# A change to a kernel

A Trainium2 kernel in raw Bass. Each change is traced through the code before it is run; then its result is given, and at the end why.

## The inputs

From the reference program:

~~~python
kernel_name = 'mk_adaln_ffn_d2_seqx_r4_6b02e6'
~~~

The reference program's inputs, by name, type and shape:

~~~text
x: float32 [32, 64, 512]
itok_B_0_7: int32 [32]
itok_Bx257_0_4111: int32 [32, 257]
itok_B_37_3939: int32 [32]
L0_cond_weights: float32 [8, 64, 64]
L0_ffn_gate_w: float32 [1408, 512]
L0_ffn_up_w: float32 [1408, 512]
L0_ffn_down_w: float32 [512, 1408]
L0_ffn_gate_s: float32 [1408]
L0_ffn_up_s: float32 [1408]
L0_ffn_down_s: float32 [512]
L1_cond_Wq: float32 [512, 512]
L1_cond_Wk: float32 [256, 512]
L1_cond_Wv: float32 [256, 512]
L1_cond_Wo: float32 [512, 512]
L1_cond_q_norm_scale: float32 [64]
L1_cond_k_norm_scale: float32 [64]
L1_cond_k_blocks: float32 [4112, 4, 16, 64]
L1_cond_v_blocks: float32 [4112, 4, 16, 64]
L1_ffn_gate_w: float32 [8, 512]
L1_ffn_W: float32 [512, 512]
L1_ffn_atoms: float32 [64, 4096]
L1_ffn_expert_atom_weights: float32 [8, 64]
L1_ffn_importance: float32 [8, 4096]
L1_ffn_mask_idx: int32 [4096]
~~~

## The kernel

This version passes the check below. Parts that the changes do not touch are left out, as marked.

~~~python
from contextlib import ExitStack
import numpy as np
import concourse.bass as bass
from concourse import mybir
F32 = mybir.dt.float32
F32R = mybir.dt.float32r
I32 = mybir.dt.int32
ALU = mybir.AluOpType
ACT = mybir.ActivationFunctionType
AX = mybir.AxisListType.X
P = 128
B, C, T = 32, 64, 512
TOK = B * C
KT = T // P
NSUB = 8
INTER = 1408
IT = INTER // P
GROUPS = 4
GT = TOK // GROUPS
TPG = GT // P
SPG = B // GROUPS
PAIRS = B // 2
H, G, HD = 8, 4, 64
HALF = HD // 2
NQK = H + G
BLOCK, WINDOW, NBLK = 16, 256, 257
POOL_ROWS = 16 * NBLK * BLOCK
KEYS = WINDOW + C
KCH = (128, 128, 64)
NCH = len(KCH)
SLOTS = 21
SEG = 5
NSEG = B * SEG
SCALE = 256.0 ** -0.5
EPS = 1e-6
E, A, NS = 8, 64, 4096
SCH = NS // P
TBL = T * T
KEY = float(POOL_ROWS + 1)
SKIP = float(1 << 20)
MASKED = -1.0e30
TWO_PI = 2 * np.pi
# ... lines 43 to 45 left out
MAGIC = 1.5 * 2.0**23
PI_IN = 3.1415925
class Count:
    def __init__(self, start=0):
        self.n = start
    def next(self):
        self.n += 1
        return self.n
def kernel_body(nc, x, kv_lens, subjects, tables, cond_w, gate_t, up_t, down_t, gate_s, up_s, down_s,
                          wqkv_t, wo_t, q_norm, k_norm, kv_cache, inv_freq, route_t, w_t, atoms, expert_atom,
                          importance, mask_col, mask_row, out, dbg=None):
    q_dram = nc.dram_tensor("q_dram", (TOK, T), F32, kind="Internal").ap()
    kv_dram = nc.dram_tensor("kv_dram", (TOK, T), F32, kind="Internal").ap()
    x1_dram = nc.dram_tensor("x1_dram", (TOK, T), F32, kind="Internal").ap()
    table_dram = nc.dram_tensor("table_dram", (TBL + P, E), F32, kind="Internal").ap()
    sbuf_map = [(nc.sbuf_base + 31) // 32 * 32]
    def place(name, shape, dt=F32):
        off = sbuf_map[0]
        sbuf_map[0] = off + (int(np.prod(shape[1:])) * 4 + 31) // 32 * 32
        return nc.alloc_sbuf_tensor_at(name, list(shape), dt, offset=off)
    with ExitStack() as ctx:
        def sem(name):
            return ctx.enter_context(nc.semaphore(name))
        def psum(name, shape):
            return ctx.enter_context(nc.psum_tensor(name, shape, F32))
        ident = place("ident", (P, P))
# ... lines 72 to 76 left out
        before = place("before", (P, E, E))
# ... lines 78 to 87 left out
        us = place("us", (P, IT))
# ... lines 89 to 99 left out
        RCOLS = T // 4
# ... lines 101 to 153 left out
        hdn = place("hdn", (P, 2, GT))
        hdn_hi = place("hdn_hi", (P, 3, GT))
        hdn_lo = place("hdn_lo", (P, 3, GT))
        silu = place("silu", (P, 2, GT))
# ... lines 158 to 162 left out
        KCOLS = 4
        own_v = place("own_v", (P, KCOLS, NSEG))
        own_m = place("own_m", (P, KCOLS, NSEG))
        GCOLS = B * NCH // (GROUPS - 1)
# ... lines 167 to 205 left out
        EARLY = KT // 2
# ... lines 207 to 212 left out
        EPIECE = T // 4
        EPIECES = T // EPIECE
# ... lines 215 to 224 left out
        o_sb = place("o_sb", (P, 2, G * HD))
# ... lines 226 to 242 left out
        PIECE = T // 8
        PIECES = T // PIECE
        STAGES = 4
# ... lines 246 to 258 left out
        oT = place("oT", (P, 2, 2, 2, C))
# ... lines 260 to 266 left out
        def bk(n):
            return bank[n // 2][:, n % 2, :]
# ... lines 269 to 272 left out
        TABLE_INIT = 16 * (T // RCOLS * KT + 1)
# ... lines 274 to 300 left out
        cw_loaded = sem("cw_loaded")
        def load_blocks(eng, first, end, loaded):
            with eng.Fori(first, end) as b:
                q = eng.snap(eng.value_load(kv_i[0:1, bass.ds(b, 1)], min_val=0, max_val=(NBLK - 1) * BLOCK - C - 1) >> 4)
                slot = eng.snap((q >= 16) * (q - 16)).with_bounds(min_val=0, max_val=NBLK - SLOTS)
                eng.dma_start(tb_i[:, bass.ds(b, 1), :],
                              tables[bass.ds(b * NBLK + slot, SLOTS)].rearrange("(a n) -> a n", a=1).to_broadcast([P, SLOTS])).then_inc(loaded, 16)
        def load_x(eng, g):
            eng.dma_start(xc[:, :, :], x[bass.ds(g * GT, GT), :].rearrange("(k p) t -> p k t", p=P)).then_inc(xc_loaded, 16)
            for s in range(SPG):
                r = eng.value_load(subj[0:1, bass.ds(g * SPG + s, 1)], min_val=0, max_val=NSUB - 1)
                half = s % 2 * C
                eng.dma_start(cw[half:half + C, s // 2, half:half + C], cond_w[bass.ds(r, 1), :, :].rearrange("a c d -> (a c) d")).then_inc(cw_loaded, 16)
        with nc.Block() as block:
# ... lines 315 to 336 left out
            def _(pool):
                pool.memset(cw[:, :, :], 0.0).then_inc(cw_zero, 1)
                pool.memset(ident[:, :], 0.0).then_inc(ident_ready, 1)
                pool.memset(lowtri[:, :], 1.0).then_inc(ident_ready, 1)
                pool.memset(zero8[:, :], 0.0)
# ... lines 342 to 366 left out
            def _(act):
# ... lines 368 to 373 left out
                act.dma_start(gs[:, :], gate_s).then_inc(weights_loaded, 16)
                act.dma_start(us[:, :], up_s).then_inc(weights_loaded, 16)
                act.dma_start(route_w[:, :, :], route_t.rearrange("(k p) n -> p k n", p=P)).then_inc(weights_loaded, 16)
                act.activation(sig[:, :, :], sig[:, :, :], ACT.Sigmoid).then_inc(sig_ready, 1)
# ... lines 378 to 387 left out
            def _(pe):
                pe.wait_ge(ident_ready, 6)
                pe.wait_ge(eaw_norm, 1)
                pe.transpose(bk(0)[0:A, 0:E], eaw[:, :], ident[0:E, 0:E]).then_inc(eaw_T, 1)
                pe.wait_ge(eaw_Tsb, 1)
                for s in range(SCH):
# ... lines 394 to 520 left out
        WEIGHTS = 16 * 5
# ... lines 522 to 526 left out
        silu_ready = sem("silu_ready")
        hdn_ready = sem("hdn_ready")
        hdn_hi_ready = sem("hdn_hi_ready")
        hdn_split = sem("hdn_split")
        down_ps = sem("down_ps")
        DOWNS = IT - 1 + TPG
# ... lines 533 to 547 left out
        OWN = GCOLS // KCOLS
        OWN_STEPS = 5 + 7 * OWN
        DSTEPS = 52 + OWN_STEPS
        index_step = sem("index_step")
        def each_group(eng, group):
            with eng.Fori(0, GROUPS - 1) as g:
                group(g, False)
            group(GROUPS - 1, True)
# ... lines 556 to 564 left out
        def copy_idx(pool, u, p):
            cols = bass.ds(p * (2 * NCH), 2 * NCH)
            pool.tensor_copy(idx_c[u][:, :], own_cache[:, cols]).then_inc(idx_copied, 1)
            pool.tensor_copy(idx_n[u][:, :], own_new[:, cols]).then_inc(idx_copied, 1)
        def gather_cache(pool, u):
            for b in range(2):
                for c in range(2):
                    pool.indirect_dma_start(kv_t[u][b][:, c, :], None, kv_cache,
                                            bass.IndirectOffsetOnAxis(idx_c[u][:, b * NCH + c:b * NCH + c + 1], 0),
                                            bounds_check=POOL_ROWS - 1, oob_is_err=False).then_inc(kv_gathered[u], 16)
        def gather_new(pool, u):
            for b in range(2):
                for c, rows in enumerate(KCH):
                    pool.indirect_dma_start(kv_t[u][b][0:rows, c, :], None, kv_dram,
                                            bass.IndirectOffsetOnAxis(idx_n[u][0:rows, b * NCH + c:b * NCH + c + 1], 0),
                                            bounds_check=TOK - 1, oob_is_err=False).then_inc(kv_gathered[u], 16)
        with nc.Block() as block:
            @block.sync
            def _(sp):
# ... lines 584 to 588 left out
                def load_piece(piece):
                    k, r = piece // EPIECES, piece % EPIECES
                    sp.dma_start(early_stage[:, piece % 4, :, :], table_dram[k * P * T:(k + 1) * P * T, :].rearrange(
                        "(p r) e -> p r e", p=P)[:, r * EPIECE:(r + 1) * EPIECE, :]).then_inc(early_loaded[piece % 4], 16)
                def load_xr(g):
                    sp.dma_start(xr[:, :, :], x[bass.ds(g * GT, GT), :].rearrange("(k p) t -> p k t", p=P)).then_inc(xr_loaded, 16)
                def group(g, last):
                    def store_x1(j):
                        sp.wait_ge(res_ready, g * TPG + j + 1)
                        sp.dma_start(x1_dram[bass.ds(g * GT + j * P, P), :], x1[:, j, :]).then_inc(x1_stored[j], 16)
                    def store_qkv(j):
                        sp.wait_ge(qk_ready, g * TPG + j + 3)
                        sp.dma_start(q_dram[bass.ds(g * GT + j * P, P), :], q_out[:, j % 2, :]).then_inc(q_stored[j % 2], 16)
                        sp.dma_start(kv_dram[bass.ds(g * GT + j * P, P), :], kv_out[:, j % 2, :]).then_inc(kv_stored[j % 2], 16)
                    if not last:
                        sp.wait_ge(proj_ps, g * KT + KT)
                        load_x(sp, g + 1)
                    if last:
                        sp.wait_ge(entry_added, 16 * SCH)
                        sp.wait_ge(down_ps, GROUPS * DOWNS)
                        for piece in range(4):
                            load_piece(piece)
                    for j in range(TPG):
                        store_x1(j)
                    if not last:
                        load_xr(g + 1)
                    if last:
                        for piece in range(4, EARLY * EPIECES):
                            sp.wait_ge(early_ready, piece - 3)
                            load_piece(piece)
                    for j in range(TPG):
                        store_qkv(j)
# ... lines 621 to 624 left out
                for s in q_stored + kv_stored:
                    sp.wait_ge(s, 16 * (GROUPS * TPG // 2) + 16)
            @block.tensor
            def _(pe):
                pe.wait_ge(weights_loaded, WEIGHTS)
                def project(g):
                    pe.wait_ge(xc_loaded, g * 16 + 16)
                    pe.wait_ge(cw_loaded, g * (16 * SPG) + 16 * SPG)
                    for k in range(KT):
                        for j in range(TPG):
                            mm = pe.matmul(bk(k)[:, j * P:(j + 1) * P], xc[:, j, k * P:(k + 1) * P], cw[:, j, :],
                                           start=True, stop=True)
                        mm.then_inc(proj_ps, 1)
                def all_groups(form):
                    gate, up, down_rows = (gate_w, up_w, down_w) if form == F32R else (gate_raw, up_raw, down_raw)
                    def group(g, last):
                        def gate_up(i):
                            if i < 2:
                                pe.wait_ge(qkv_copied, g * TPG + i + 1)
                            else:
                                pe.wait_ge(hdn_ready, g * IT + i - 1)
                            if i == 0:
                                pe.wait_ge(h_ready, g * KT + KT)
                            for w, half in ((gate, 0), (up, 1)):
                                for k in range(KT):
                                    for n, part in enumerate((hT_hi, hT_lo)):
                                        mm = pe.matmul(bk(2 * (i % 2) + half), w[:, k, i * P:(i + 1) * P],
                                                       part[:, k, :].bitcast(form), start=(k == 0 and n == 0), stop=(k == KT - 1 and n == 1))
                            mm.then_inc(gu_ps, 1)
                        def down(i):
                            pe.wait_ge(hdn_split, g * IT + i + 1)
                            if i == 0:
                                pe.wait_ge(x1T_ready, g * TPG + 1)
                            for j in range(TPG):
                                for n, part in enumerate((hdn_hi, hdn_lo)):
                                    mm = pe.matmul(bk(4 + j), part[:, i % 3, j * P:(j + 1) * P].bitcast(form),
                                                   down_rows[:, i, :], start=(i == 0 and n == 0), stop=(i == IT - 1 and n == 1))
                                if i == IT - 1 or j == TPG - 1:
                                    mm.then_inc(down_ps, 1)
                        def turn(j):
                            pe.wait_ge(res_ready, g * TPG + j + 1)
                            for k in range(KT):
                                mm = pe.transpose(bk(4 + j)[:, k * P:(k + 1) * P], x1[:, j, k * P:(k + 1) * P], ident[:, :])
                            mm.then_inc(x1T_ps, 1)
                        def qkv(j):
                            pe.wait_ge(x1T_ready, g * TPG + j + 2)
                            if j >= 2:
                                pe.wait_ge(qkv_copied, g * TPG + j + 1)
                            elif not last:
                                pe.wait_ge(h_ready, (g + 1) * KT + 2 * j + 2)
                            for half in range(2):
                                for k in range(KT):
                                    mm = pe.matmul(bk(2 * (j % 2) + half), x1T[:, k, j * P:(j + 1) * P], wqkv[:, k, half * T:(half + 1) * T],
                                                   start=(k == 0), stop=(k == KT - 1))
                            mm.then_inc(qkv_ps, 1)
                        for i in range(IT):
                            gate_up(i)
                            if i >= 2:
                                down(i - 2)
                        down(IT - 2)
                        down(IT - 1)
                        if not last:
                            project(g + 1)
                        turn(0)
                        turn(1)
                        qkv(0)
                        turn(2)
                        qkv(1)
                        turn(3)
                        qkv(2)
                        qkv(3)
# ... lines 696 to 704 left out
            def _(act):
                act.sem_inc(x1T_ready, 1)
                act.sem_inc(qkv_copied, 2)
                def high_h(g, k):
                    act.wait_ge(proj_ps, g * KT + k + 1)
                    act.activation(hT_hi[:, k, :].bitcast(F32R), bk(k), ACT.Copy).then_inc(h_hi, 1)
                def group(g, last):
                    def high_hdn(i):
                        act.wait_ge(hdn_ready, g * IT + i + 1)
                        if i >= 3:
                            act.wait_ge(down_ps, g * DOWNS + i - 2)
                        act.activation(hdn_hi[:, i % 3, :].bitcast(F32R), hdn[:, i % 2, :], ACT.Copy).then_inc(hdn_hi_ready, 1)
                    for i in range(IT):
                        act.wait_ge(gu_ps, g * IT + i + 1)
                        act.activation(silu[:, i % 2, :], bk(2 * (i % 2)), ACT.Silu, scale=gs[:, i:i + 1]).then_inc(silu_ready, 1)
                        if i >= 1:
                            high_hdn(i - 1)
                    high_hdn(IT - 1)
                    def x1T_copy(j):
                        act.wait_ge(x1T_ps, g * TPG + j + 1)
                        act.activation(x1T[:, :, j * P:(j + 1) * P], bk(4 + j).rearrange("p (k n) -> p k n", n=P), ACT.Copy).then_inc(x1T_ready, 1)
                    def qkv_copy(j):
                        act.wait_ge(qkv_ps, g * TPG + j + 1)
                        act.wait_ge(qk_ready, g * TPG + j + 1)
                        act.wait_ge(kv_stored[j % 2], g * 32 + 16 * (j // 2) + 16)
                        act.activation(sq[:, :], bank[j % 2][:, :, :].rearrange("p a n -> p (a n)")[:, 0:NQK * HD], ACT.Square).then_inc(qkv_sq, 1)
                        act.activation(raw[:, j % 2, :], bank[j % 2][:, :, :].rearrange("p a n -> p (a n)")[:, 0:NQK * HD], ACT.Copy)
                        act.activation(kv_out[:, j % 2, G * HD:], bk(2 * (j % 2) + 1)[:, G * HD:], ACT.Copy).then_inc(qkv_copied, 1)
                    def roots(j):
                        act.wait_ge(std_arg, g * TPG + j + 1)
                        act.activation(ssum[:, 2, :], ssum[:, 1, :], ACT.Sqrt).then_inc(std_ready, 1)
                    def early_parts(n):
                        if last:
                            for piece in (2 * n, 2 * n + 1):
                                k, r = piece // EPIECES, piece % EPIECES
                                act.wait_ge(down_ps, GROUPS * DOWNS)
                                act.wait_ge(early_loaded[piece % 4], piece // 4 * 16 + 16)
                                act.activation(experts_hi[k][:, :, r * EPIECE:(r + 1) * EPIECE],
                                               early_stage[:, piece % 4, :, :].rearrange("p r e -> p e r"), ACT.Copy).then_inc(early_hi, 1)
                    if not last:
                        high_h(g + 1, 0)
                        high_h(g + 1, 1)
                    x1T_copy(0)
                    if not last:
                        high_h(g + 1, 2)
                        high_h(g + 1, 3)
                    x1T_copy(1)
                    early_parts(0)
                    qkv_copy(0)
                    x1T_copy(2)
                    roots(0)
                    early_parts(1)
                    qkv_copy(1)
                    x1T_copy(3)
                    roots(1)
                    early_parts(2)
                    qkv_copy(2)
                    roots(2)
                    early_parts(3)
                    qkv_copy(3)
                    roots(3)
# ... lines 766 to 769 left out
            def _(dve):
# ... lines 771 to 775 left out
                def istep(*ins):
                    for one in ins:
                        one.then_inc(index_step, 1)
                        m.next()
                    dve.wait_ge(index_step, m.n)
                def look_up(to, which):
                    istep(dve.tensor_tensor(oh[:, :, :], which.unsqueeze(2).to_broadcast([P, B, SLOTS]),
                                            io21[:, :].unsqueeze(1).to_broadcast([P, B, SLOTS]), ALU.is_equal))
                    istep(dve.tensor_tensor(oh[:, :, :], oh[:, :, :], tb_f[:, :, :], ALU.mult))
                    istep(dve.tensor_reduce(to, oh[:, :, :], AX, ALU.add))
                def slot_places():
                    istep(dve.tensor_scalar(slot0[:, :], kvq[:, :], float(WINDOW // BLOCK), 0.0, ALU.subtract, ALU.max),
                          dve.tensor_tensor(posk_i[:, :, :], kv_f[:, :].unsqueeze(2).to_broadcast([P, B, NCH]),
                                            jcol[:, :].unsqueeze(1).to_broadcast([P, B, NCH]), ALU.add))
                    istep(dve.tensor_scalar(posk_i[:, :, :], posk_i[:, :, :], 0.0, None, ALU.max))
                    istep(dve.tensor_scalar(slot_i[:, :, :], posk_i[:, :, :], 4, None, ALU.arith_shift_right),
                          dve.tensor_scalar(off_i[:, :, :], posk_i[:, :, :], 15, None, ALU.bitwise_and))
                    istep(dve.tensor_copy(rel[:, :, :], slot_i[:, :, :]),
                          dve.tensor_copy(off_f[:, :, :], off_i[:, :, :]),
                          dve.tensor_copy(tb_f[:, :, :], tb_i[:, :, :]))
                    istep(dve.tensor_tensor(rel[:, :, :], rel[:, :, :], slot0[:, :].unsqueeze(2).to_broadcast([P, B, NCH]), ALU.subtract))
                def slot_rows():
                    istep(dve.scalar_tensor_tensor(out=key_addr[:, :].rearrange("p (b c) -> p b c", c=NCH), in0=kblk[:, :, :],
                                                   scalar=float(BLOCK), in1=off_f[:, :, :], op0=ALU.mult, op1=ALU.add))
                def segment(i):
                    istep(dve.scalar_tensor_tensor(out=seg_rel[:, :], in0=kvq[:, :], scalar=float(i), in1=slot0[:, :],
                                                   op0=ALU.add, op1=ALU.subtract),
                          dve.tensor_scalar(seg_t[:, :, i], kvr[:, :], -1.0, float(BLOCK * i), ALU.mult, ALU.add),
                          dve.tensor_scalar(seg_hi[:, :, i], kvr[:, :], -1.0, float(BLOCK * (i + 1)), ALU.mult, ALU.add))
                    look_up(seg_start[:, :, i], seg_rel[:, :])
                def segment_rows():
                    istep(dve.tensor_scalar(seg_t[:, :, :], seg_t[:, :, :], 0.0, None, ALU.max),
                          dve.tensor_scalar(seg_hi[:, :, :], seg_hi[:, :, :], float(C), None, ALU.min),
                          dve.tensor_scalar(seg_start[:, :, :], seg_start[:, :, :], float(BLOCK), None, ALU.mult))
                    number = bbase[:, :].unsqueeze(2).to_broadcast([P, B, SEG])
                    istep(dve.tensor_tensor(seg_lo[:, :, :], seg_t[:, :, :], number, ALU.add),
                          dve.tensor_tensor(seg_len[:, :, :], seg_hi[:, :, :], seg_t[:, :, :], ALU.subtract),
                          dve.tensor_tensor(seg_start[:, :, 0], seg_start[:, :, 0], kvr[:, :], ALU.add))
                    istep(dve.scalar_tensor_tensor(out=seg_key[:, :, :], in0=seg_lo[:, :, :], scalar=KEY, in1=seg_start[:, :, :],
                                                   op0=ALU.add, op1=ALU.subtract))
                def index_work(i):
                    if i == 1:
                        slot_places()
                    elif 2 <= i < 2 + NCH:
                        look_up(kblk[:, :, i - 2], rel[:, :, i - 2])
                    elif i >= 2 + NCH and i - 2 - NCH < SEG:
                        if i == 2 + NCH:
                            slot_rows()
                        segment(i - 2 - NCH)
                    elif i == IT - 1:
                        segment_rows()
                def low_h(g, k):
                    dve.wait_ge(h_hi, g * KT + k + 1)
                    dve.tensor_tensor(hT_lo[:, k, :].bitcast(F32R), bk(k), hT_hi[:, k, :], ALU.subtract).then_inc(h_ready, 1)
                def group(g, last, first=False):
                    n = Count()
                    def owners(c):
                        full = [P, KCOLS, NSEG]
                        flat = lambda t: t[:, :, :].rearrange("p b i -> p (b i)")
                        wide = lambda t: flat(t).unsqueeze(1).to_broadcast(full)
                        addr = key_addr[:, bass.ds((g - 1) * GCOLS + c * KCOLS, KCOLS)]
                        if c >= 1:
                            dve.wait_ge(d0, g * DSTEPS + n.n)
                        dve.tensor_tensor(own_v[:, :, :], addr.unsqueeze(2).to_broadcast(full), wide(seg_start), ALU.subtract).then_inc(d0, 1)
                        dve.wait_ge(d0, g * DSTEPS + n.next())
                        dve.tensor_tensor(own_m[:, :, :], own_v[:, :, :], wide(seg_len), ALU.is_lt).then_inc(d0, 1)
                        dve.wait_ge(d0, g * DSTEPS + n.next())
                        dve.scalar_tensor_tensor(out=own_m[:, :, :], in0=own_v[:, :, :], scalar=0.0, in1=own_m[:, :, :],
                                                 op0=ALU.is_ge, op1=ALU.mult).then_inc(d0, 1)
                        dve.wait_ge(d0, g * DSTEPS + n.next())
                        dve.sem_inc(own_gate, 1)
                        for k in range(KCOLS):
                            at = c * KCOLS + k
                            dve.tensor_tensor_reduce(own_v[:, k, :], own_m[:, k, :], flat(seg_key), 1.0, 0.0, ALU.mult, ALU.max,
                                                     found[:, at:at + 1]).then_inc(d0, 1)
                            n.next()
                    def own_rows():
                        cols = bass.ds((g - 1) * GCOLS, GCOLS)
                        addr = key_addr[:, cols]
                        dve.wait_ge(d0, g * DSTEPS + n.n)
                        dve.tensor_scalar(owned[:, :], found[:, :], 0.0, SKIP, ALU.is_gt, ALU.mult).then_inc(d0, 1)
                        dve.wait_ge(d0, g * DSTEPS + n.next())
                        dve.tensor_tensor(own_cache[:, cols], owned[:, :], addr, ALU.add).then_inc(d0, 1)
                        dve.tensor_scalar(found[:, :], found[:, :], SKIP - KEY - 1.0, None, ALU.add).then_inc(d0, 1)
                        n.next()
                        dve.wait_ge(d0, g * DSTEPS + n.next())
                        dve.tensor_tensor(found[:, :], found[:, :], owned[:, :], ALU.subtract).then_inc(d0, 1)
                        dve.wait_ge(d0, g * DSTEPS + n.next())
                        dve.tensor_tensor(own_new[:, cols], found[:, :], addr, ALU.add).then_inc(d0, 1)
                        dve.wait_ge(d0, g * DSTEPS + n.next())
                    def low_hdn(i):
                        dve.wait_ge(hdn_hi_ready, g * IT + i + 1)
                        dve.tensor_tensor(hdn_lo[:, i % 3, :].bitcast(F32R), hdn[:, i % 2, :], hdn_hi[:, i % 3, :],
                                          ALU.subtract).then_inc(hdn_split, 1)
                    for i in range(IT):
                        dve.wait_ge(silu_ready, g * IT + i + 1)
                        if i >= 2:
                            dve.wait_ge(hdn_split, g * IT + i - 1)
                        dve.scalar_tensor_tensor(out=hdn[:, i % 2, :], in0=bk(2 * (i % 2) + 1), scalar=us[:, i:i + 1], in1=silu[:, i % 2, :],
                                                 op0=ALU.mult, op1=ALU.mult).then_inc(hdn_ready, 1)
                        if i >= 1:
                            low_hdn(i - 1)
                        if first:
                            index_work(i)
                        elif 1 <= i <= OWN:
                            owners(i - 1)
                        elif i == OWN + 1:
                            own_rows()
                    low_hdn(IT - 1)
                    def residual(j):
                        dve.wait_ge(down_ps, g * DOWNS + IT + j)
                        if j == 0:
                            dve.wait_ge(xr_loaded, g * 16 + 16)
                        dve.wait_ge(x1_stored[j], g * 16 + 16)
                        dve.tensor_tensor(x1[:, j, :], bk(4 + j), dscale[:, :], ALU.mult).then_inc(d0, 1)
                        dve.wait_ge(d0, g * DSTEPS + n.next())
                        dve.tensor_tensor(x1[:, j, :], x1[:, j, :], xr[:, j, :], ALU.add).then_inc(res_ready, 1)
                    def rotate(j):
                        heads = raw[:, j % 2, :].rearrange("p (h d) -> p h d", d=HD)
                        wide = [P, NQK, HALF]
                        tile_cos = cos[:, bass.ds(g * TPG + j, 1), :].to_broadcast(wide)
                        tile_sin = sin[:, bass.ds(g * TPG + j, 1), :].to_broadcast(wide)
                        dve.wait_ge(qkv_sq, g * TPG + j + 1)
                        dve.tensor_reduce(ssum[:, 0, :], sq[:, :].rearrange("p (h d) -> p h d", d=HD), AX, ALU.add).then_inc(d0, 1)
                        dve.wait_ge(d0, g * DSTEPS + n.next())
                        dve.tensor_scalar(ssum[:, 1, :], ssum[:, 0, :], 1.0 / HD, EPS, ALU.mult, ALU.add).then_inc(std_arg, 1)
                        dve.wait_ge(qkv_copied, g * TPG + j + 3)
                        dve.tensor_tensor(heads, heads, nscale[:, :, :], ALU.mult).then_inc(d0, 1)
                        dve.wait_ge(d0, g * DSTEPS + n.next())
                        dve.wait_ge(std_ready, g * TPG + j + 1)
                        dve.reciprocal(ssum[:, 0, :], ssum[:, 2, :]).then_inc(d0, 1)
                        dve.wait_ge(d0, g * DSTEPS + n.next())
                        dve.tensor_tensor(heads, heads, ssum[:, 0, :].unsqueeze(2).to_broadcast([P, NQK, HD]), ALU.mult).then_inc(d0, 1)
                        dve.wait_ge(d0, g * DSTEPS + n.next())
                        x_lo, x_hi = heads[:, :, 0:HALF], heads[:, :, HALF:HD]
                        dve.wait_ge(q_stored[j % 2], g * 32 + 16 * (j // 2) + 16)
                        dve.wait_ge(kv_stored[j % 2], g * 32 + 16 * (j // 2) + 16)
                        for part, (first, second, op) in enumerate(((x_lo, x_hi, ALU.subtract), (x_hi, x_lo, ALU.add))):
                            dve.tensor_tensor(rot_a[:, :, :], first, tile_cos, ALU.mult).then_inc(d0, 1)
                            dve.tensor_tensor(rot_b[:, :, :], second, tile_sin, ALU.mult).then_inc(d0, 1)
                            n.next()
                            dve.wait_ge(d0, g * DSTEPS + n.next())
                            at = slice(part * HALF, (part + 1) * HALF)
                            dve.tensor_tensor(q_out[:, j % 2, :].rearrange("p (h d) -> p h d", d=HD)[:, :, at],
                                              rot_a[:, 0:H, :], rot_b[:, 0:H, :], op).then_inc(d0, 1)
                            last = dve.tensor_tensor(kv_out[:, j % 2, 0:G * HD].rearrange("p (h d) -> p h d", d=HD)[:, :, at],
                                                     rot_a[:, H:NQK, :], rot_b[:, H:NQK, :], op)
                            last.then_inc(d0, 1)
                            n.next()
                            dve.wait_ge(d0, g * DSTEPS + n.next())
                        dve.sem_inc(qk_ready, 1)
                    residual(0)
                    residual(1)
                    if not last:
                        low_h(g + 1, 0)
                        low_h(g + 1, 1)
                    residual(2)
                    if not last:
                        low_h(g + 1, 2)
                        low_h(g + 1, 3)
                    residual(3)
                    rotate(0)
                    rotate(1)
                    rotate(2)
                    rotate(3)
                    assert n.n == DSTEPS - (OWN_STEPS if first else 0), n.n
                    if first:
                        dve.sem_inc(d0, OWN_STEPS)
                for k in range(KT):
                    low_h(0, k)
                group(0, False, first=True)
                with dve.Fori(1, GROUPS - 1) as g:
                    group(g, False)
                group(GROUPS - 1, True)
            @block.gpsimd
            def _(pool):
                Q = T // RCOLS
                for c in range(KT):
                    for h in range(Q):
                        if Q * c + h >= 1:
                            pool.wait_ge(table_init, 16 * (Q * c + h))
                        part = wT_sb[:, c, h * RCOLS:(h + 1) * RCOLS]
                        pool.tensor_copy(wexp[:, :, :], part.unsqueeze(2).to_broadcast([P, RCOLS, E])).then_inc(wexp_full, 1)
                        pool.wait_ge(wexp_full, Q * c + h + 1)
                        pool.dma_start(table_dram[c * P * T:(c + 1) * P * T, :].rearrange("(p h r) e -> p h (r e)", p=P, h=Q)[:, h, :],
# ... lines 961 to 979 left out
                for piece in range(EARLY * EPIECES):
                    k, r = piece // EPIECES, piece % EPIECES
                    at = slice(r * EPIECE, (r + 1) * EPIECE)
                    pool.wait_ge(early_hi, piece + 1)
                    pool.tensor_tensor(experts_lo[k][:, :, at], early_stage[:, piece % 4, :, :].rearrange("p r e -> p e r"),
                                       experts_hi[k][:, :, at].bitcast(F32), ALU.subtract).then_inc(early_ready, 1)
        if dbg == 1:
            return locals()
# ... lines 988 to 1009 left out
        o_ps = sem("o_ps")
        o_ready = sem("o_ready")
        oT_ps = sem("oT_ps")
        oT_ready = sem("oT_ready")
        yT_ps = sem("yT_ps")
        yT_ready = sem("yT_ready")
        lg_ps = sem("lg_ps")
        lg_read = sem("lg_read")
        lg_negmax = sem("lg_negmax")
        lg_exp = sem("lg_exp")
# ... lines 1020 to 1025 left out
        ROUTE_STEPS = 11
        GATHERS = 16 * (4 + 2 * NCH)
        KBANKS = ((0, 1), (5, 7))
        def each_pair(eng, pair):
            pair(0, 0, None, (1, 1, 0))
            with eng.Fori(0, PAIRS // 2 - 1) as i:
                pair(i * 2 + 1, 1, i * 2, (i * 2 + 2, 0, i + 1))
                pair(i * 2 + 2, 0, i * 2 + 1, (i * 2 + 3, 1, i + 1))
            pair(PAIRS - 1, 1, PAIRS - 2, None)
        with nc.Block() as block:
# ... lines 1036 to 1061 left out
                def pair(p, u, use):
                    copy_idx(pool, u, p)
                    pool.wait_ge(idx_copied, p * 2 + 2)
                    pool.sem_inc(idx_taken, 1)
                    pool.wait_ge(o_ps, p * 2 + 2)
                    pool.sem_inc(idx_taken, 1)
                    gather_cache(pool, u)
                    pool.wait_ge(kv_gathered[u], use * GATHERS + 16 * 4)
                    pool.sem_inc(idx_taken, 1)
                    gather_new(pool, u)
                    pool.wait_ge(kv_gathered[u], use * GATHERS + GATHERS)
                    pool.sem_inc(idx_taken, 1)
# ... lines 1074 to 1078 left out
            def _(pe):
# ... lines 1080 to 1082 left out
                def mix_expert(m, e, tiles=range(KT)):
                    if 0 in tiles:
                        pe.wait_ge(mix_done, m * E + (e + 1))
                    for k in tiles:
                        for n, (y, w) in enumerate(((yT_hi, experts_hi), (yT_hi, experts_lo), (yT_lo, experts_hi))):
                            mm = pe.matmul(bk(5 + 2 * (e % 2)), y[:, k, :], w[k][:, e, :],
                                           start=(k == 0 and n == 0), stop=(k == KT - 1 and n == 2))
                    if KT - 1 in tiles:
                        mm.then_inc(mix_ps, 1)
                def logits(m):
                    for n, (y, r) in enumerate(((yT_hi, route_hi), (yT_hi, route_lo), (yT_lo, route_hi))):
                        if n != 1:
                            pe.wait_ge(yT_ready, m * 2 + (1 if n == 0 else 2))
                        for k in range(KT):
                            mm = pe.matmul(bk(3)[:, 0:E], y[:, k, :], r[:, k, :],
                                           start=(n == 0 and k == 0), stop=(n == 2 and k == KT - 1))
                    mm.then_inc(lg_ps, 1)
                def turn_k(pr, b):
                    p, u, use = pr
                    for gp in range(2):
                        for c, rows in enumerate(KCH):
                            mm = pe.transpose(bk(KBANKS[b][gp])[:, c * P:c * P + rows], kv_t[u][b][0:rows, c, gp * P:(gp + 1) * P],
                                              ident[0:rows, 0:rows])
                    mm.then_inc(kT_ps, 1)
                def turn_q(pr):
                    p, u, use = pr
                    pe.wait_ge(q_loaded[u], use * 16 + 16)
                    for k in range(KT):
                        mm = pe.transpose(bk(6)[:, k * P:(k + 1) * P], q_t[:, u, k * P:(k + 1) * P], ident[:, :])
                    mm.then_inc(qT_ps, 1)
                def pair(p, u, mix, nxt):
                    def score(s):
                        b, gp, g = s // 4, s // 2 % 2, s % 2
                        rows = slice(g * HD, (g + 1) * HD)
                        if s == 0:
# ... lines 1118 to 1122 left out
                        for n, (q, k) in enumerate(((qT_hi, kT_hi), (qT_hi, kT_lo), (qT_lo, kT_hi))):
                            mm = pe.matmul(bk(s % 2)[:, 0:KEYS], q[rows, gp, b, :, :].rearrange("p h t -> p (h t)"), k[rows, b, gp, :],
                                           start=(n == 0), stop=(n == 2))
                        mm.then_inc(score_ps, 1)
                    score(0)
                    for s in range(8):
                        if s < 7 and mix is not None:
                            score(s + 1)
                        if s == 0 and mix is not None:
                            logits(mix)
                            pe.wait_ge(kT_ready, p * 4 + 4)
                            mix_expert(mix, 0, range(KT // 2))
                        pe.wait_ge(prob_ready, p * 8 + (s + 1))
                        for c, rows in enumerate(KCH):
                            mm = pe.transpose(bk(4)[0:rows, c * P:(c + 1) * P], prob[:, s % 2, c * P:c * P + rows], ident[:, :])
                        mm.then_inc(pT_ps, 1)
                        if s < 7 and mix is None:
                            score(s + 1)
                        if mix is not None:
                            mix_expert(mix, s, range(KT // 2, KT) if s == 0 else range(KT))
                        pe.wait_ge(pT_ready, p * 8 + (s + 1))
                        b, g = s // 4, s % 4
                        for c, rows in enumerate(KCH):
                            mm = pe.matmul(bk(2 if b else 6)[:, g * HD:(g + 1) * HD], pT[0:rows, s % 2, c, :],
                                           kv_t[u][b][0:rows, c, (G + g) * HD:(G + g + 1) * HD], start=(c == 0), stop=(c == NCH - 1))
                        if g == 3:
                            mm.then_inc(o_ps, 1)
                    if nxt is not None:
                        pe.wait_ge(kv_gathered[nxt[1]], nxt[2] * GATHERS + GATHERS)
                        pe.wait_ge(sm_ready, p * 8 + 10)
                        turn_k(nxt, 0)
                    if mix is not None:
                        pe.wait_ge(lg_read, mix + 1)
                    pe.wait_ge(o_ready, p * 2 + 2)
                    for b in range(2):
                        for gp in range(2):
                            at = (2 * b + gp) * P
                            mm = pe.transpose(bk(3)[:, at:at + P], o_sb[:, b, gp * P:(gp + 1) * P], ident[:, :])
                    mm.then_inc(oT_ps, 1)
                    if nxt is not None:
                        turn_q(nxt)
                    if mix is None:
                        pe.wait_ge(wo_loaded, 16)
                    pe.wait_ge(oT_ready, p + 1)
                    for d in range(KT):
                        for k in range(KT):
                            mm = pe.matmul(bk(2)[:, d * P:(d + 1) * P], wo[:, k, d * P:(d + 1) * P],
                                           oT[:, :, k // 2, k % 2, :], start=(k == 0), stop=(k == KT - 1))
                    mm.then_inc(yT_ps, 1)
                    if nxt is not None:
                        if mix is not None:
                            pe.wait_ge(mix_done, mix * E + (E + 2))
                        turn_k(nxt, 1)
                    if mix is None:
                        pe.wait_ge(experts_ready, (KT - EARLY) * PIECES)
                pe.wait_ge(kv_gathered[0], GATHERS)
                turn_k((0, 0, 0), 0)
                turn_q((0, 0, 0))
                turn_k((0, 0, 0), 1)
                pe.wait_ge(route_split, 2)
                each_pair(pe, pair)
                logits(PAIRS - 1)
                for e in range(E):
                    mix_expert(PAIRS - 1, e)
            @block.scalar
            def _(act):
                for s in out_stored:
                    act.sem_inc(s, 16)
                def store(m, u):
                    act.wait_ge(mix_done, m * E + (E + 2))
                    act.dma_start(out[bass.ds(m * P, P), :], acc[:, u, :]).then_inc(out_stored[u], 16)
                def kT_copy(p, b):
                    act.wait_ge(kT_ps, p * 2 + (b + 1))
                    for gp in range(2):
                        act.activation(kT_hi[:, b, gp, :], bk(KBANKS[b][gp])[:, 0:KEYS], ACT.Copy).then_inc(kT_hi_ready, 1)
                def qT_copy(p):
                    act.wait_ge(qT_ps, p + 3)
                    for gp in range(2):
                        act.activation(qT_hi[:, gp, :, :, :].rearrange("p b h t -> p h b t"),
                                       bk(6)[:, gp * T // 2:(gp + 1) * T // 2].rearrange("p (h b t) -> p h b t", h=2, b=2),
                                       ACT.Copy).then_inc(qT_hi_ready, 1)
                def high_part(piece):
                    k, r = piece // PIECES, piece % PIECES
                    act.wait_ge(piece_loaded[piece % STAGES], piece // STAGES * 16 + 16)
                    act.activation(experts_hi[EARLY + k][:, :, r * PIECE:(r + 1) * PIECE],
                                   stage[:, piece % STAGES, :, :].rearrange("p r e -> p e r"), ACT.Copy).then_inc(piece_hi, 1)
                def route_exp(p):
                    act.wait_ge(lg_negmax, p + 1)
                    act.activation(rt[:, 2, :], lg[:, :], ACT.Exp, bias=rt[:, 1, 0:1]).then_inc(lg_exp, 1)
                def pair(p, u, mix, nxt):
                    def exponential(s):
                        act.wait_ge(nmx_ready, p * 8 + (s + 1))
                        act.activation(prob[:, s % 2, :], prob[:, s % 2, :], ACT.Exp, bias=nmx[:, s:s + 1], scale=SCALE,
                                       accum_out=rsum[:, s:s + 1]).then_inc(prob_ready, 1)
                    for s in range(8):
                        if s != 1 or mix is None:
                            exponential(s)
                        if s == 0 and mix is not None:
                            exponential(1)
                            route_exp(mix)
                        if mix is None:
                            high_part(2 * s)
                        act.wait_ge(pT_ps, p * 8 + (s + 3))
                        act.activation(pT[:, s % 2, 0:2, :], bk(4)[:, 0:2 * P].rearrange("p (c t) -> p c t", c=2), ACT.Copy)
                        act.activation(pT[0:C, s % 2, 2, :], bk(4)[0:C, 2 * P:3 * P], ACT.Copy).then_inc(pT_ready, 1)
                        if mix is None:
                            high_part(2 * s + 1)
                    act.wait_ge(oT_ps, p + 1)
                    act.activation(oT[:, :, :, :, :].rearrange("p b g h t -> p (b g h t)"), bk(3), ACT.Copy).then_inc(oT_ready, 1)
                    if nxt is not None:
                        kT_copy(nxt[0], 0)
                        qT_copy(nxt[0])
                    act.wait_ge(yT_ps, p + 1)
                    act.activation(yT_hi[:, :, :], bk(2).rearrange("p (k n) -> p k n", n=P), ACT.Copy).then_inc(yT_ready, 1)
                    if nxt is not None:
                        kT_copy(nxt[0], 1)
                    if mix is not None:
                        store(mix, 1 - u)
                kT_copy(0, 0)
                qT_copy(0)
                kT_copy(0, 1)
                each_pair(act, pair)
                route_exp(PAIRS - 1)
                store(PAIRS - 1, 1)
                for s in out_stored:
                    act.wait_ge(s, 16 * (PAIRS // 2) + 16)
            @block.vector
            def _(dve):
                dve.sem_inc(sm_ready, 2)
                dve.sem_inc(mix_done, 2)
                def mix_add(m, u, e):
                    dve.wait_ge(mix_ps, m * E + (e + 1))
                    dve.wait_ge(mix_done, m * E + (e + 2))
                    dve.scalar_tensor_tensor(out=acc[:, u, :], in0=bk(5 + 2 * (e % 2)), scalar=rt[:, 6, e:e + 1], in1=acc[:, u, :],
                                             op0=ALU.mult, op1=ALU.add).then_inc(mix_done, 1)
                def kT_copy(p, b):
                    for gp in range(2):
                        dve.wait_ge(kT_hi_ready, p * 4 + (2 * b + gp + 1))
                        dve.tensor_tensor(kT_lo[:, b, gp, :], bk(KBANKS[b][gp])[:, 0:KEYS], kT_hi[:, b, gp, :].bitcast(F32),
                                          ALU.subtract).then_inc(kT_ready, 1)
                def qT_copy(p):
                    dve.wait_ge(qT_hi_ready, p * 2 + 2)
                    for gp in range(2):
                        dve.tensor_tensor(qT_lo[:, gp, :, :, :].rearrange("p b h t -> p h b t"),
                                          bk(6)[:, gp * T // 2:(gp + 1) * T // 2].rearrange("p (h b t) -> p h b t", h=2, b=2),
                                          qT_hi[:, gp, :, :, :].rearrange("p b h t -> p h b t").bitcast(F32),
                                          ALU.subtract).then_inc(qT_ready, 1)
                def make_mask(p, b):
                    first = thr[:, bass.ds(p * 2 + b, 1)].to_broadcast([P, KEYS])
                    dve.tensor_tensor(mask[:, b, :], jrow[:, :], first, ALU.is_lt).then_inc(mask_step, 1)
                    dve.wait_ge(mask_step, p * 4 + (2 * b + 1))
                    dve.scalar_tensor_tensor(out=mask[:, b, :], in0=mask[:, b, :], scalar=MASKED, in1=band[:, :],
                                             op0=ALU.mult, op1=ALU.add).then_inc(mask_step, 1)
                def route(p):
                    n = Count()
                    def step(ins):
                        ins.then_inc(route_step, 1)
                        dve.wait_ge(route_step, p * ROUTE_STEPS + n.next())
                    dve.wait_ge(lg_ps, p + 1)
                    dve.tensor_scalar(lg[:, :], bk(3)[:, 0:E], 50.0, -50.0, ALU.min, ALU.max).then_inc(lg_read, 1)
                    dve.wait_ge(lg_read, p + 1)
                    step(dve.tensor_reduce(rt[:, 0, 0:1], lg[:, :], AX, ALU.max))
                    dve.tensor_scalar(rt[:, 1, 0:1], rt[:, 0, 0:1], -1.0, None, ALU.mult).then_inc(lg_negmax, 1)
# ... lines 1286 to 1299 left out
                def low_parts(s):
                    for piece in range(2 * s, 2 * s + 2):
                        k, r = piece // PIECES, piece % PIECES
                        dve.wait_ge(piece_hi, piece + 1)
                        at = slice(r * PIECE, (r + 1) * PIECE)
                        dve.tensor_tensor(experts_lo[EARLY + k][:, :, at], stage[:, piece % STAGES, :, :].rearrange("p r e -> p e r"),
                                          experts_hi[EARLY + k][:, :, at].bitcast(F32), ALU.subtract).then_inc(experts_ready, 1)
                def pair(p, u, mix, nxt):
                    def finish(s):
                        b = s // 4
                        if s % 4 == 3:
                            dve.wait_ge(prob_ready, p * 8 + (s + 1))
                            dve.reciprocal(rinv[:, 4 * b:4 * b + 4], rsum[:, 4 * b:4 * b + 4]).then_inc(rinv_step, 1)
                        if mix is not None:
                            if s == 0:
                                dve.wait_ge(acc_loaded[1 - u], (mix - (1 - u)) * 8 + 16)
                            mix_add(mix, 1 - u, s)
                        if s % 4 == 3:
                            dve.wait_ge(rinv_step, p * 2 + (b + 1))
                            dve.wait_ge(o_ps, p * 2 + (b + 5))
                            dve.tensor_tensor(o_sb[:, b, :].rearrange("p (g d) -> p g d", g=G),
                                              bk(2 if b else 6)[:, 0:G * HD].rearrange("p (g d) -> p g d", g=G),
                                              rinv[:, 4 * b:4 * b + 4].unsqueeze(2).to_broadcast([P, G, HD]), ALU.mult).then_inc(o_ready, 1)
                    dve.wait_ge(mask_step, p * 4 + 4)
                    for s in range(8):
# ... lines 1325 to 1330 left out
                        dve.tensor_scalar(nmx[:, s:s + 1], mx[:, s:s + 1], -SCALE, None, ALU.mult).then_inc(nmx_ready, 1)
                        if s == 1 and mix is not None:
                            route(mix)
                        if s >= 1:
                            finish(s - 1)
                        if 1 <= s < 7 and mix is None:
                            low_parts(s - 1)
                        if s == 5 and nxt is not None:
                            make_mask(nxt[0], 0)
                    if nxt is not None:
                        make_mask(nxt[0], 1)
                    finish(7)
                    if mix is None:
                        low_parts(6)
                        low_parts(7)
# ... lines 1346 to 1399 left out
def kernel(**inputs):
# ... lines 1401 to 1406 left out
    for name, a in _arrays(inputs).items():
        a = _np.ascontiguousarray(a)
        arrays[f"in_{name}"] = a
        args[name] = nc.dram_tensor(f"in_{name}", a.shape, _mybir.dt.from_np(a.dtype), kind="ExternalInput").ap()
    args["out"] = nc.dram_tensor("out_dram", (TOK, T), F32, kind="ExternalOutput").ap()
# ... lines 1412 to 1415 left out
~~~

## The check

Each version is built for the chip and then run in the instruction-level simulator with its race detector on. The run must end, and the outputs must be finite and agree with the reference within bounds. A version can fail by a data race, a semaphore race, a deadlock, NaN or inf, wrong values, a read of memory that it has not written, or a refusal by the build. The simulator fills memory that was never written with NaN and refuses most reads of bytes that still belong to an earlier tile.

## Change 1, to the kernel above

~~~diff
--- before.py
+++ after.py
@@ -827,6 +827,12 @@
                 def low_h(g, k):
                     dve.wait_ge(h_hi, g * KT + k + 1)
                     dve.tensor_tensor(hT_lo[:, k, :].bitcast(F32R), bk(k), hT_hi[:, k, :], ALU.subtract).then_inc(h_ready, 1)
+                def gated(g, i):
+                    dve.wait_ge(silu_ready, g * IT + i + 1)
+                    if i >= 2:
+                        dve.wait_ge(hdn_split, g * IT + i - 1)
+                    dve.scalar_tensor_tensor(out=hdn[:, i % 2, :], in0=bk(2 * (i % 2) + 1), scalar=us[:, i:i + 1], in1=silu[:, i % 2, :],
+                                             op0=ALU.mult, op1=ALU.mult).then_inc(hdn_ready, 1)
                 def group(g, last, first=False):
                     n = Count()
                     def owners(c):
@@ -868,11 +874,8 @@
                         dve.tensor_tensor(hdn_lo[:, i % 3, :].bitcast(F32R), hdn[:, i % 2, :], hdn_hi[:, i % 3, :],
                                           ALU.subtract).then_inc(hdn_split, 1)
                     for i in range(IT):
-                        dve.wait_ge(silu_ready, g * IT + i + 1)
-                        if i >= 2:
-                            dve.wait_ge(hdn_split, g * IT + i - 1)
-                        dve.scalar_tensor_tensor(out=hdn[:, i % 2, :], in0=bk(2 * (i % 2) + 1), scalar=us[:, i:i + 1], in1=silu[:, i % 2, :],
-                                                 op0=ALU.mult, op1=ALU.mult).then_inc(hdn_ready, 1)
+                        if i >= 1 or first:
+                            gated(g, i)
                         if i >= 1:
                             low_hdn(i - 1)
                         if first:
@@ -923,6 +926,8 @@
                             last.then_inc(d0, 1)
                             n.next()
                             dve.wait_ge(d0, g * DSTEPS + n.next())
+                            if part == 0 and j == TPG - 1 and not last:
+                                gated(g + 1, 0)
                         dve.sem_inc(qk_ready, 1)
                     residual(0)
                     residual(1)
@@ -1147,23 +1152,24 @@
                                            kv_t[u][b][0:rows, c, (G + g) * HD:(G + g + 1) * HD], start=(c == 0), stop=(c == NCH - 1))
                         if g == 3:
                             mm.then_inc(o_ps, 1)
+                    def turn_o(b):
+                        pe.wait_ge(o_ready, p * 2 + (b + 1))
+                        for gp in range(2):
+                            mm = pe.transpose(bk(3 + b)[:, gp * P:(gp + 1) * P], o_sb[:, b, gp * P:(gp + 1) * P], ident[:, :])
+                        mm.then_inc(oT_ps, 1)
+                    if mix is not None:
+                        pe.wait_ge(lg_read, mix + 1)
+                    turn_o(0)
                     if nxt is not None:
                         pe.wait_ge(kv_gathered[nxt[1]], nxt[2] * GATHERS + GATHERS)
                         pe.wait_ge(sm_ready, p * 8 + 10)
                         turn_k(nxt, 0)
-                    if mix is not None:
-                        pe.wait_ge(lg_read, mix + 1)
-                    pe.wait_ge(o_ready, p * 2 + 2)
-                    for b in range(2):
-                        for gp in range(2):
-                            at = (2 * b + gp) * P
-                            mm = pe.transpose(bk(3)[:, at:at + P], o_sb[:, b, gp * P:(gp + 1) * P], ident[:, :])
-                    mm.then_inc(oT_ps, 1)
+                    turn_o(1)
                     if nxt is not None:
                         turn_q(nxt)
                     if mix is None:
                         pe.wait_ge(wo_loaded, 16)
-                    pe.wait_ge(oT_ready, p + 1)
+                    pe.wait_ge(oT_ready, p * 2 + 2)
                     for d in range(KT):
                         for k in range(KT):
                             mm = pe.matmul(bk(2)[:, d * P:(d + 1) * P], wo[:, k, d * P:(d + 1) * P],
@@ -1227,8 +1233,10 @@
                         act.activation(pT[0:C, s % 2, 2, :], bk(4)[0:C, 2 * P:3 * P], ACT.Copy).then_inc(pT_ready, 1)
                         if mix is None:
                             high_part(2 * s + 1)
-                    act.wait_ge(oT_ps, p + 1)
-                    act.activation(oT[:, :, :, :, :].rearrange("p b g h t -> p (b g h t)"), bk(3), ACT.Copy).then_inc(oT_ready, 1)
+                    for b in range(2):
+                        act.wait_ge(oT_ps, p * 2 + (b + 1))
+                        act.activation(oT[:, b, :, :, :].rearrange("p g h t -> p (g h t)"), bk(3 + b)[:, 0:2 * P],
+                                       ACT.Copy).then_inc(oT_ready, 1)
                     if nxt is not None:
                         kT_copy(nxt[0], 0)
                         qT_copy(nxt[0])
~~~

### Trace

1. Hunks in order.
 - New `gated(g, i)`: the old inline block as a function. It waits on `silu_ready` and `hdn_split`, reads `bk(2*(i%2)+1)`, `us` and `silu`, writes `hdn[:, i%2]`, and increments `hdn_ready`.
 - The FFN loop calls it only under `if i >= 1 or first`.
 - `rotate`: after part 0 of `j == TPG - 1`, a call `gated(g + 1, 0)` under `not last`.
 - PE pair: `turn_o(b)` transposes half b of `o_sb` into `bk(3 + b)` columns 0:256, with one `oT_ps` increment each. `turn_o(0)` now precedes `turn_k(nxt, 0)`, and the `oT_ready` wait becomes `p*2+2`.
 - ACT pair: two copies into `oT[:, b]`, waits `oT_ps >= p*2+b+1`, two `oT_ready` increments.

2. Operands of `gated`. `us`, `silu`, `hdn` and `bk` live in the enclosing scope, and the body equals the removed lines with both waits kept. It has one PSUM input (`bk`), which is legal for VectorE. For group 0, `first=True`, so i=0..10 all run as before: `hdn_ready` goes 1..11. Group 0 is unchanged up to `rotate`.

3. For later groups the loop omits i=0, so a call in the previous group's `rotate(3)` has to supply it. Which `last` does its condition read? The lines inside `rotate(j)` are:
 - `last = dve.tensor_tensor(kv_out[:, j % 2, 0:G * HD]...)`
 - `last.then_inc(d0, 1)`
 - `if part == 0 and j == TPG - 1 and not last:`
 The assignment is in the body of `rotate`, so Python makes `last` local to the whole of `rotate`; the parameter of `group` is hidden. At the test, `last` is the object returned by `dve.tensor_tensor`, assigned a few lines above, so there is no unbound-name error. An instruction handle carrying `.then_inc` is truthy unless its class defines a falsy value, and nothing printed suggests that. `not last` is therefore False in every group, and `gated(g + 1, 0)` is never emitted.

4. Emission by group. Group 0: 11 increments of `hdn_ready`. Groups 1 and 2 (the `Fori(1, GROUPS - 1)` body) and group 3: i=1..10, 10 increments each. The other engines still count IT = 11 per group. The assertion on `n.n` is untouched, because `gated` does not call `n.next()`, so the build does not notice.

5. Group 1 by hand, start `hdn_ready` = 11, `silu_ready` = 11, `hdn_split` = 11.
 - PE `gate_up(0)` and `gate_up(1)` wait on `qkv_copied` and `h_ready`, which do not depend on the missing work. ACT writes silu(0), `silu_ready` 12, then silu(1), `silu_ready` 13.
 - DVE at i=0 does nothing from the FFN. At i=1, `gated(1, 1)` waits `silu_ready >= 13`, writes `hdn[:, 1]`, `hdn_ready` 12.
 - ACT `high_hdn(0)` waits `hdn_ready >= 12`, now met by `gated(1, 1)`. It reads `hdn[:, 0]`, which holds i=10 of group 0: written memory, but stale. `hdn_hi_ready` becomes 12 and `low_hdn(0)` brings `hdn_split` to 12.
 - PE `gate_up(2)` waits `hdn_ready >= 12`, met. It overwrites bank pair 0/1; silu(0) has finished reading `bk(0)`, since `gated(1, 1)` waited for the later silu(1). Nobody reads `bk(1)` for i=0.

6. Does the shifted count open a race before anything stops? Middle trip i=5: `gate_up(5)` waits `hdn_ready >= 15`. With the deficit, 15 is reached by `gated(1, 4)`, one step later than the intended `gated(1, 3)`, so the overwrite of `bk(2)`/`bk(3)` is guarded more tightly. `gated(1, 5)` waits `hdn_split >= 15`, which is `low_hdn(3)`, the last reader of `hdn[:, 1]`. `high_hdn(4)` waits 16, reached by `gated(1, 5)`, which writes slot 1 while slot 0 is read. `gated(1, 6)` writes slot 0 only after `hdn_split >= 16`, thus after `high_hdn(4)` and `low_hdn(4)`. No unordered pair appears, and all increments of `hdn_ready` come from DVE.

7. Last trip of group 1. ACT: silu(10) sets `silu_ready` 22. DVE `gated(1, 10)` waits 22 and sets `hdn_ready` 21. ACT `high_hdn(9)` waits `hdn_ready >= 11+9+1 = 21`, met. Then ACT `high_hdn(10)` waits `hdn_ready >= 22`. DVE's stream continues with `low_hdn(9)`, index work, then `low_hdn(10)`, which waits `hdn_hi_ready >= 22`; that is the increment of `high_hdn(10)`. The next `gated` is in group 2, behind `low_hdn(10)` in DVE's in-order queue. PE reaches `down(10)`, which waits `hdn_split >= 22`, also from `low_hdn(10)`. ACT and DVE wait on each other for good, PE behind them. This holds on every schedule.

8. Could the pipeline stop even sooner? `owners` and `own_rows` wait only on `d0` with an unchanged count in the printed lines; PE's `gate_up(10)` needs 20, met by `gated(1, 9)`. The stop is at `high_hdn(10)` of group 1.

9. `turn_o`, banks. `turn_o(0)` writes `bk(3)` after `lg_read >= mix + 1`, so the logits are read. `turn_o(1)` writes `bk(4)`, last read by the ACT pT copies. It waits `o_ready >= p*2+2`; that DVE step waits `o_ps` from PE's last PV matmuls, which waited `pT_ready`. So the reads are over. Next pair's P transposes into `bk(4)` come after PE's `oT_ready >= p*2+2`, thus after both copies.

10. `turn_o`, counts and layout. Pair 0: `oT_ps` 1, 2 and `oT_ready` 1, 2, wait 2. Pair 15: 31, 32, wait 32. Old columns `(2*b+gp)*P` map to oT's (b, g, h, t) order; half b has 256 columns = 2·2·64, so `oT[:, b]` from columns 0:256 gives the same bytes. ACT does both copies before `kT_copy(nxt, 0)`; PE issues `turn_k(nxt, 0)` between, which needs only `kv_gathered` and `sm_ready`. Gathers wait on `o_ps >= p*2+2`, already issued earlier on PE. No cycle in the printed lines. Lines 1118 to 1122 in `score` are left out; whether one names `oT_ready` is not visible, and the second block stops earlier anyway.

11. Weighing. The attention hunk looks sound where visible. The FFN hunk loses the i=0 gating product of groups 1 to 3, because `last` inside `rotate` is the instruction handle. Stale `hdn` in group 1 would give wrong values, but the run cannot finish: `hdn_ready` tops out at 21 while ACT needs 22. The forecast is a deadlock in the second block, in group 1. The small remaining doubt is whether the handle is truthy.

Verdict before the run: it deadlocks (chance of passing: 3 in 100).

### Result

The version deadlocked.

~~~text
DeadlockException: Deadlock detected!
simulate(): machine quiescent with 22 timeline(s) still parked — deadlock:
  Core 0: ACT waits for DVE, DVE waits for ACT.
  The program has branches, so an instruction said to be still to come may never run.
  Core 0: ACT is stuck at I-2672 (RegisterAlu, just before kernel.py:716): hdn_ready (Sem141) is 21 and must be >= 22. DVE I-3184 (T
~~~

## Trying a fix

Steps 3, 7 and 8 found it. ACT stands before line 716, in `high_hdn(10)` of group 1: `hdn_ready` is 21 and needs 11+10+1 = 22. The DVE part is cut. The repair must free `group`'s `last` in `rotate`, so the handle takes another name.

~~~diff
--- before.py
+++ after.py
@@ -922,7 +922,7 @@
                             dve.tensor_tensor(q_out[:, j % 2, :].rearrange("p (h d) -> p h d", d=HD)[:, :, at],
                                               rot_a[:, 0:H, :], rot_b[:, 0:H, :], op).then_inc(d0, 1)
-                            last = dve.tensor_tensor(kv_out[:, j % 2, 0:G * HD].rearrange("p (h d) -> p h d", d=HD)[:, :, at],
+                            kv_part = dve.tensor_tensor(kv_out[:, j % 2, 0:G * HD].rearrange("p (h d) -> p h d", d=HD)[:, :, at],
                                                      rot_a[:, H:NQK, :], rot_b[:, H:NQK, :], op)
-                            last.then_inc(d0, 1)
+                            kv_part.then_inc(d0, 1)
                             n.next()
                             dve.wait_ge(d0, g * DSTEPS + n.next())
~~~

`rotate(3)` now emits `gated(g + 1, 0)` in groups 0 to 2, so every group supplies 11 increments. Its `silu_ready` wait needs `gate_up(0)`, freed by `qkv_copy(2)`, and ACT past `roots(3)`, whose `std_arg` comes before the call; neither needs the late `qk_ready`. `d0` is untouched. The risk is the attention hunk, never reached so far: the printed counts and banks agree, but left-out lines may use `oT_ps` or `oT_ready`. Chance of passing: 88 in 100.

The patched version passed the check.

The run confirms the rename as a cure: no wait is added, the early `gated(g + 1, 0)` stays, and nothing is given up. The forecast's "every group supplies 11 increments" is false: groups 0 to 3 emit 12, 11, 11 and 10, which makes 44. The attention hunk passed along with it, but the left-out lines that the try names as a risk are still not shown; the patched version was not run on a chip.

## Why change 1 failed

The deciding rule is Python scoping, read from the code: an assignment anywhere in a nested function makes the name local to that whole function, unless the function declares it `nonlocal` or `global`. The semaphore arithmetic follows from it. Before the change `rotate` assigned `last` but never tested it, and the inline block ran for every i, so the shadowing was harmless. A chip would hang too (not run): the hang-debugging page of the Trainium skill lists unsatisfiable semaphore waits as a cause of hangs.

The trace in hindsight. The forecast was right, by the real cause. Step 3 decided it with the shadowed `last`; steps 4, 5 and 7 carried the count. Step 7 is false in "index work": `index_work` runs only under `if first`, and in group 1 at i = 10 nothing stands between `low_hdn(9)` and `low_hdn(10)`, because OWN = 32 // 4 = 8 and `own_rows` came at i = 9. This changes no wait. Step 6 is false in that `gated(1, 5)` writes slot 1 "while slot 0 is read": `high_hdn(4)` reads slot 0 only after the increment of `gated(1, 5)`, so the two are ordered, and the step's conclusion stands. The deadlock and the pass after the rename settle the doubt of steps 3 and 11 whether the handle is truthy. Step 10 left `score`'s hidden lines open; the patched version keeps the `turn_o` form, so the simulator accepts it, which settles nothing about the chip.

To carry over. When a call is moved into a nested Python function under a flag from the enclosing function, check whether the nested function assigns that name anywhere. Then count the moved increment per group against every wait on it.
